# A change to a kernel

A Trainium2 kernel in raw Bass. Each change is traced through the code before it is run; then its result is given, and at the end why.

## The inputs

The reference program's inputs, by name, type and shape:

~~~text
L0_attn_x: float32 [2, 1024, 256]
L0_attn_W_qkv: float32 [768, 256]
L0_attn_b_qkv: float32 [768]
L0_attn_W_out: float32 [256, 256]
L0_attn_b_out: float32 [256]
L0_ffn_gate_w: float32 [16, 256]
L0_ffn_expert_up_w: float32 [16, 352, 256]
L0_ffn_expert_down_w: float32 [16, 256, 176]
L0_ffn_shared_up_w: float32 [704, 256]
L0_ffn_shared_down_w: float32 [256, 352]
L0_c: float32 [2, 256]
L0_wmod: float32 [256, 1536]
~~~

## The kernel

This version passes the check below. Parts that the changes do not touch are left out, as marked.

~~~python
from contextlib import ExitStack
import concourse.bass as bass
from concourse import mybir
F32 = mybir.dt.float32
BF16 = mybir.dt.bfloat16
ALU = mybir.AluOpType
ACT = mybir.ActivationFunctionType
AX = mybir.AxisListType
P = 128
B, S, H = 2, 1024, 256
NH, HD = 16, 16
T = B * S
KH = H // P
NT = T // P
CH = 512
NC = T // CH
TPC = CH // P
HG = 4
NG = NH // HG
NIT = B * NG
KT = S // P
EPS = 1e-5
SCALE = float(HD) ** -0.5
NEG = -1.0e30
F32R = mybir.dt.float32r
NE, EI = 16, 176
NGR, TOPG, TOPK = 4, 2, 4
EPG = NE // NGR
SI = 2 * EI
NSH = -(-SI // P)
NRT = NE * EI // P
NFT = NSH + NRT
WF = 2 * KH * P + H
CWRING = 2
CW_LAG = 4
WRING = 5
AHEAD = 2
assert NFT % WRING == 0 and NRT % CWRING == 0
CW_RUNS = [[(e, max(0, e * EI - i * P), min(P, (e + 1) * EI - i * P))
            for e in range(i * P // EI, ((i + 1) * P - 1) // EI + 1)] for i in range(NRT)]
def cw_count(i):
    return 16 * sum(len(CW_RUNS[k]) for k in range(i % CWRING, i + 1, CWRING))
ROUTE_STEPS = 24
SLOTS = 3
LAST_SLOT = (NIT - 1) % SLOTS
SLOT_ORDER = [i for i in range(SLOTS) if i != LAST_SLOT] + [LAST_SLOT]
EARLY_BYTES = 4 * (4 * KH * CH + 2 * CH + 2 * KH * 2 * H + 2 * KH * H + KH * 6 * H + 4 + H)
LATE_BYTES = 4 * (2 * KH * CH + TPC * H + B * KH * H + KH * NE + NE * NE + NGR * NGR
                  + TPC * (6 + 8 * NE + 3 * NGR + 2 * NGR * NGR + 2 * NE * NE)
                  + (CWRING + 1) * CH)
Q_PARTS = (0, 1, 2, 0, 1, 0)
K_PARTS = (0, 0, 0, 1, 1, 2)
NPR = len(Q_PARTS) * HD
NAUG = NPR + 3
STAGE_DMAS = S // CH + 1
PART_RUNS = (((0, 3, 0), (3, 2, 0), (5, 1, 0)), ((0, 3, 0), (3, 2, 1), (5, 1, 2)))
assert all(Q_PARTS[f + i] == p + i for f, n, p in PART_RUNS[0] for i in range(n))
assert all(K_PARTS[f + i] == p for f, n, p in PART_RUNS[1] for i in range(n))
ROWS = [(i, True, 0, (i + 1) * P) for i in range(TPC)]
for _i in range(TPC, KT):
    ROWS += [(_i, False, 0, CH), (_i, True, CH, (_i + 1) * P - CH)]
STEPS = [(qc, kt) for qc in range(S // CH) for kt in range(TPC * (qc + 1))]
NS = len(STEPS)
UNITS = len(ROWS) * HG
HEADS = NS * HG
EXP = 2
RING = 3
assert UNITS % RING == 0 and HEADS % RING == 0
assert len(ROWS) == NS
def on_diagonal(s):
    qc, kt = STEPS[s]
    return kt >= TPC * qc
EXTRA = 120
PRODUCTS_AFTER = HG - 1
def masked_before(s):
    return sum(HG // 2 for t in range(s) if on_diagonal(t))
NMASK = masked_before(NS)
def interleave():
    unit_cost = [w + 200 for _, _, _, w in ROWS for _ in range(HG)]
    head_cost = [CH - max(0, kt - TPC * qc) * P + EXTRA for qc, kt in STEPS for _ in range(HG)]
    order, u, units, heads = [], 0, 0, 0
    for p in range(HEADS):
        s = p // HG
        order.append(("scores", p))
        heads += head_cost[p]
        while u < UNITS and units * sum(head_cost) < heads * sum(unit_cost):
            order.append(("unit", u))
            units += unit_cost[u]
            u += 1
            if u == HG * TPC:
                order.append(("parts", 0))
        if p % HG == PRODUCTS_AFTER:
            order.append(("products", s - 1))
            if s == 1:
                order.append(("max", 1))
            if s == 3:
                order.append(("out", 1))
            if s == 6:
                order.append(("max", 0))
            if s == 8:
                order.append(("out", 0))
    assert u == UNITS and order.index(("parts", 0)) < order.index(("max", 0))
    return order
ORDER = interleave()
BACK = (7, 4)
LATE_PROJECT = (5, 7, 9, 11, 33, 35, 38, 41)
LATE_TURN, LATE_ROOT, LATE_TURN2 = (0, 7), 3, 5
M_ORDER = (0, 2, 1, 3)
QK_RING = 3
PER = 3
OVER = PER * (4 * KH + 4)
LN2_STEPS = 2 * TPC + 2
STATS_AT, AGGR_AT, ROOT_AT, NORM_AT = 1, 2, 3, 4
TURN2_AT = (6, 8)
LOGITS_AT = 10
SOFTMAX_AT, EXP_AT, ROUTE_AT = 11, 12, 13
TURNW_AT = NFT - 1
ROUTE_CUTS = (2, 5, 8, 11, 14, 15, 16, 17, 18, 19, 22, ROUTE_STEPS)
assert len(ROUTE_CUTS) == TURNW_AT - ROUTE_AT + 1
PROJECT = {}
for _c, _f in ((2, 12), (3, 18)):
    PROJECT.update({_f: [("turn", _c, 0)], _f + 1: [("turn", _c, 1)], _f + 2: [("project", _c, 0)],
                    _f + 4: [("project", _c, 1)]})
def LATE_BANK(c, i):
    return i if c < S // CH else 7
def program(nc, x, wqk, bqk, wv, bv, wout, bout, cT, wmod, wgate, wffn, qkd, cwd, out):
    with ExitStack() as ctx:
        scope = [ctx]
        def sb(name, shape, dt):
            return scope[-1].enter_context(nc.sbuf_tensor(name, shape, dt))
        def sem(name):
            return ctx.enter_context(nc.semaphore(name))
        X = sb("X", [P, NT, H], F32)
        Wo = sb("Wo", [P, KH, H], F32)
        Bo = sb("Bo", [P, H], F32)
        cS = sb("cS", [P, KH, B], F32)
        cE = sb("cE", [P, 3, KH, B], F32)
        modT = sb("modT", [P, 10, B], F32)
        gbS, gbN, gbA = (sb(n, [P, KH, B], F32) for n in ("gbS", "gbN", "gbA"))
        gate = sb("gate", [P, B, H], F32)
        gbias = sb("gbias", [P, B, H], F32)
        ident = sb("ident", [P, P], F32)
        identb = sb("identb", [P, P], BF16)
        mask = sb("mask", [P, P], BF16)
        stats = sb("stats", [P, NT, 6], F32)
        mv = sb("mv", [P, NT, 2], F32)
        vare, rvar, rstd = (sb(n, [P, NT], F32) for n in ("vare", "rvar", "rstd"))
        stats2 = sb("stats2", [P, TPC, 6], F32)
        mv2 = sb("mv2", [P, TPC, 2], F32)
        vare2, rvar2, rstd2 = (sb(n, [P, TPC], F32) for n in ("vare2", "rvar2", "rstd2"))
        modC = sb("modC", [P, 6, NC], F32)
        AP = sb("AP", [P, 2, 3, 4, CH], BF16)
        PT = [AP[:, i] for i in range(2)]
        A = AP[:, :, :, :, :].rearrange("p i a m c -> p (i a m c)").bitcast(F32)[:, 0:NIT * CH].rearrange(
            "p (q t n d) -> p q t n d", n=NIT, q=S // CH, t=TPC)
        OT = [sb(f"OT{i}", [P, CH], F32) for i in range(2)]
        mxA = sb("mxA", [P, KT, HG], F32)
        mxB = sb("mxB", [P, TPC, HG], F32)
        mr = sb("mr", [P, HG, TPC], F32)
        MP = sb("MP", [P, 3, HG, TPC], BF16)
        MT = [sb(f"MT{i}", [3 * HG * TPC, P], BF16) for i in range(2)]
        R = sb("R", [P, TPC, HG], F32)
        tick = sb("tick", [P, NMASK], F32)
        early = ctx.enter_context(ExitStack())
        scope.append(early)
        hh = [sb(f"hh{i}", [P, KH, CH], F32R) for i in range(2)]
        hl = [sb(f"hl{i}", [P, KH, CH], F32R) for i in range(2)]
        Rq = [sb(f"Rq{i}", [P, CH], F32) for i in range(2)]
        Wqkh, Wqkl = (sb(n, [P, KH, 2 * H], F32R) for n in ("Wqkh", "Wqkl"))
        Wvh, Wvl = (sb(n, [P, KH, H], F32R) for n in ("Wvh", "Wvl"))
        Wm = sb("Wm", [P, KH, 6 * H], F32)
        Bqk = sb("Bqk", [P, 4], F32)
        Bv = sb("Bv", [P, H], F32)
        scope.pop().close()
        AT = sb("AT", [P, KH, CH], F32)
        xm = sb("xm", [P, TPC, H], F32)
        hv = sb("hv", [P, KH, CH], F32)
        Wog = sb("Wog", [P, B, KH, H], F32)
        Wg = sb("Wg", [P, KH, NE], F32)
        lower = sb("lower", [P, NE, NE], F32)
        lowg = sb("lowg", [P, NGR, NGR], F32)
        cwT = sb("cwT", [NE, CH], F32)
        cwb = [sb(f"cwb{i}", [P, CH], F32) for i in range(CWRING)]
        rt = {name: sb("rt_" + name, [P, TPC] + shape, F32) for name, shape in (
            ("max", []), ("sum", []), ("rec", []), ("logit", [NE]), ("exp", [NE]), ("score", [NE]), ("group", [NGR]),
            ("ggt", [NGR, NGR]), ("geq", [NGR, NGR]), ("grank", [NGR]),
            ("gsel", [NGR]), ("kept", [NE]), ("masked", [NE]), ("gt", [NE, NE]), ("eq", [NE, NE]),
            ("rank", [NE]), ("w", [NE]), ("wsum", []), ("weps", []), ("wrec", []), ("cw", [NE]))}
        pad = EARLY_BYTES - LATE_BYTES
        if pad > 0:
            sb("room", [P, pad // 4], F32)
        scope.append(ctx.enter_context(ExitStack()))
        Vall = sb("Vall", [P, NIT, KT, HG, 32], F32)
        Qs, Ks, Vst = {}, {}, {}
        for i in SLOT_ORDER:
            Qs[i] = sb(f"Qs{i}", [P, S // CH, HG, CH], BF16)
            Ks[i] = sb(f"Ks{i}", [P, HG, S], BF16)
            Vst[i] = sb(f"Vst{i}", [P, KT, HG * 32], F32)
        Pr = [sb(f"Pr{i}", [P, 2, CH], F32) for i in range(4)]
        raw = Qs[2][:, :, :, :].rearrange("p a j c -> p (a j c)").bitcast(F32)
        Wqk = raw[:, 0:KH * 2 * H].rearrange("p (k n) -> p k n", k=KH)
        Wv = raw[:, KH * 2 * H:KH * 3 * H].rearrange("p (k n) -> p k n", k=KH)
        cB = raw[:, KH * 3 * H:KH * 3 * H + KH * B * P].rearrange("p (k b n) -> p k b n", k=KH, b=B)
        xn = [Pr[i][:, :, :].rearrange("p a (t h) -> p (a t) h", h=H) for i in range(2)]
        Fq = [Pr[2 + m // 2][:, m % 2, :] for m in range(4)]
        gsgn, gneg, gabs = (Vst[i][:, 0:KT // 2, :].rearrange("p k (b h) -> p (k b h)", b=1).rearrange(
            "p (b h) -> p b h", b=B) for i in range(3))
        scope.pop().close()
        Wr = [sb(f"Wr{i}", [P, WF], F32) for i in range(WRING)]
        Wh = [sb(f"Wh{i}", [P, WF], F32R) for i in range(WRING)]
        Wl = [sb(f"Wl{i}", [P, WF], F32R) for i in range(WRING)]
        Hh = sb("Hh", [P, NC, KH, CH], F32R)
        Hl = sb("Hl", [P, NC, KH, CH], F32R)
        sg = [sb(f"sg{i}", [P, CH], F32) for i in range(2)]
        su = [sb(f"su{i}", [P, CH], F32) for i in range(2)]
        sw = [sb(f"sw{i}", [P, CH], F32) for i in range(2)]
        ah = [sb(f"ah{i}", [P, CH], F32R) for i in range(2)]
        al = [sb(f"al{i}", [P, CH], F32R) for i in range(2)]
        Ys = sb("Ys", [P, KH, CH], F32)
        allb = [ctx.enter_context(nc.psum_tensor(f"bank{i}", [P, CH], F32))[:, :] for i in range(8)]
        mbank, ebank, pvb, tb = allb[0:RING], allb[RING:2 * RING], allb[6], allb[7]
        x_in = [sem(f"x_in{c}") for c in range(NC)]
        c_in = sem("c_in")
        mod_in = sem("mod_in")
        qk_in = sem("qk_in")
        v_in = sem("v_in")
        w_in = sem("w_in")
        ident_done = sem("ident_done")
        const_done = sem("const_done")
        negc_exp = sem("negc_exp")
        silu_c = sem("silu_c")
        mod_ps = sem("mod_ps")
        mod_read = sem("mod_read")
        gate_ps = sem("gate_ps")
        gate_step = sem("gate_step")
        modC_done = sem("modC_done")
        ln_step = sem("ln_step")
        rstd_done = sem("rstd_done")
        xn_ready = sem("xn_ready")
        xnT_ps = sem("xnT_ps")
        hT_ready = sem("hT_ready")
        hT_low = sem("hT_low")
        wsplit_hi = sem("wsplit_hi")
        wsplit_lo = sem("wsplit_lo")
        qk_ps = sem("qk_ps")
        qk_read = sem("qk_read")
        parts_done = [sem(f"parts_done{i}") for i in range(B)]
        split_step = sem("split_step")
        rest_done = sem("rest_done")
        round_done = sem("round_done")
        parts_out = [sem(f"parts_out{i}") for i in range(2)]
        v_ps = sem("v_ps")
        v_read = sem("v_read")
        staged_v = [sem(f"staged_v{i}") for i in range(SLOTS)]
        staged = [sem(f"staged{i}") for i in range(SLOTS)]
        m_ps = sem("m_ps")
        m_red = sem("m_red")
        mp_step = sem("mp_step")
        mpT_ps = sem("mpT_ps")
        t_read = sem("t_read")
        aug_in = [[sem(f"aug_in{i}_{h}") for h in range(2)] for i in range(SLOTS)]
        e_ps = sem("e_ps")
        exp_done = sem("exp_done")
        masked = sem("masked")
        pv_done = sem("pv_done")
        xg_ready = sem("xg_ready")
        ot_ready = sem("ot_ready")
        oT_ps = sem("oT_ps")
        rec_done = sem("rec_done")
        aT_ps = sem("aT_ps")
        aT_ready = sem("aT_ready")
        y_ps = sem("y_ps")
        xb_ready = sem("xb_ready")
        wog_done = sem("wog_done")
        x1_ready = sem("x1_ready")
        out_done = sem("out_done")
        fconst = sem("fconst")
        ln2_step = sem("ln2_step")
        rstd2_done = sem("rstd2_done")
        xm_ready = sem("xm_ready")
        wg_in = sem("wg_in")
        x2T_ps = sem("x2T_ps")
        h2_ready = sem("h2_ready")
        h2_hi = sem("h2_hi")
        h2_split = sem("h2_split")
        logit_ps = sem("logit_ps")
        rexp_done = sem("rexp_done")
        route_step = sem("route_step")
        cwT_ps = sem("cwT_ps")
        cwT_ready = sem("cwT_ready")
        w_raw = [sem(f"w_raw{i}") for i in range(WRING)]
        w_hi = sem("w_hi")
        w_lo = sem("w_lo")
        cw_out = sem("cw_out")
        cw_in = [sem(f"cw_in{i}") for i in range(CWRING)]
        silu_done = sem("silu_done")
        u_read = sem("u_read")
        u_ps = sem("u_ps")
        g_ps = sem("g_ps")
        hi_done = sem("hi_done")
        cwb_read = sem("cwb_read")
        a_ready = sem("a_ready")
        down_done = sem("down_done")
        y_read = sem("y_read")
        yT_ps = sem("yT_ps")
        fin_done = sem("fin_done")
        W_DMAS = 3
        N_CONST = 5 + SLOTS
        block = ctx.enter_context(nc.Block())
        def t_event(n, kind):
            last = isinstance(n, int) and n == NIT - 1
            return n * 4 + {"max1": 2, "out1": 3, "max0": 4, "out0": 4 if last else 5}[kind]
        def low_part(eng, ops, c):
            for k in range(KH):
                eng.wait_ge(hT_ready, 2 * (KH * c + k) + 2)
                ops.tensor_tensor(hl[c % 2][:, k, :], OT[k][:, :], hh[c % 2][:, k, :].bitcast(F32),
                                  ALU.subtract).then_inc(hT_low, 1)
        def aug(queue, slot, half):
            for part in range(3):
                queue.dma_start(
                    Qs[slot][NPR + part:NPR + part + 1, half, :, :].rearrange("o j (i q) -> o (j i) q", i=TPC),
                    MT[half][part * HG * TPC:(part + 1) * HG * TPC, :]
                ).then_inc(aug_in[slot][half], 16)
        def attention(body):
            def place(n, k=0):
                return lambda d=0: ((n + d) % SLOTS, k + (n + d) // SLOTS)
            def run(eng):
                body(-1, place(-1), True, False)
                body(0, place(0), True, False)
                with eng.Fori(0, (NIT - 2) // SLOTS) as k:
                    for j in range(SLOTS):
                        body(k * SLOTS + (1 + j), place(1 + j, k), False, False)
                body(NIT - 1, place(NIT - 1), False, True)
            return run
        def attention_loads(body):
            def run(eng):
                body(-1, 2, False)
                with eng.Fori(0, (NIT - 2) // SLOTS) as k:
                    for j in range(SLOTS):
                        body(k * SLOTS + j, j, True)
                for n in (NIT - 2, NIT - 1):
                    body(n, n % SLOTS, False)
            return run
        def chunks(body):
            def run(eng):
                body(0, True, False)
                with eng.Fori(1, NC - 1) as c:
                    body(c, False, False)
                body(NC - 1, False, True)
            return run
        @block.sync
        def _(sp):
            def load_x(c):
                sp.dma_start(X[:, c * TPC:(c + 1) * TPC, :],
                             x[c * CH:(c + 1) * CH, :].rearrange("(t p) h -> p t h", p=P)).then_inc(x_in[c], 16)
# ... lines 356 to 368 left out
            def write_parts(c):
                for i in range(4):
                    write_tile(c, i)
            def write_tile(c, i):
                b, half, m = c // (S // CH), c % (S // CH), M_ORDER[i]
                sp.wait_ge(parts_done[b], 4 * half + i + 1)
                rows = qkd[m // KH, b, (m % KH) * P:(m % KH + 1) * P, :, half * CH:(half + 1) * CH]
                for first, count, part in PART_RUNS[m // KH]:
                    src = PT[c % 2][:, part:part + 1, m, :].broadcast_to([P, count, CH]) if m // KH else (
                        PT[c % 2][:, part:part + count, m, :])
                    sp.dma_start(rows[:, first:first + count, :], src).then_inc(parts_out[c % 2], 16)
            def stage(n, slot):
                q, k = (qkd[t].rearrange("b (g j d) i s -> (b g) (d i) j s", g=NG, j=HG)[bass.ds(n, 1)].rearrange(
                    "a d j s -> (a d) j s") for t in range(2))
                for half in range(S // CH):
                    sp.dma_start(Qs[slot][0:NPR, half, :, :], q[:, :, half * CH:(half + 1) * CH]).then_inc(staged[slot], 16)
                sp.dma_start(Ks[slot][0:NPR, :, :], k).then_inc(staged[slot], 16)
            def stage_values(n, slot):
                sp.dma_start(Vst[slot][:, :, :],
                             Vall[:, bass.ds(n, 1), :, :, :].rearrange("p a k j d -> p (a k) (j d)")).then_inc(staged_v[slot], 16)
# ... lines 389 to 440 left out
            def spread(c, f):
                i = f - NSH
                if i < 0:
                    return
                if not (isinstance(c, int) and c == 0 and i < CWRING):
                    sp.wait_ge(cwb_read, c * NRT + (i - CWRING + 1))
                for e, lo, hi in CW_RUNS[i]:
                    sp.dma_start(cwb[i % CWRING][lo:hi, :],
                                 cwd[e:e + 1, bass.ds(c * CH, CH)].broadcast_to([hi - lo, CH])).then_inc(cw_in[i % CWRING], 16)
            def store(c):
                sp.wait_ge(fin_done, c * 2 + 2)
                sp.dma_start(out[bass.ds(c * CH, CH), :].rearrange("(t p) h -> p t h", p=P),
                             X[:, bass.ds(c * TPC, TPC), :]).then_inc(out_done, 16)
# ... lines 454 to 542 left out
            def ffn(c):
                for f in range(NFT):
                    r = f % WRING
                    pool.wait_ge(w_hi, c * NFT + (f + 1))
                    if not (isinstance(c, int) and c == 0 and f < WRING):
                        pool.wait_ge(down_done, c * NFT + (f - WRING + 1))
                    nc.gpsimd.tensor_tensor(Wl[r][:, :], Wr[r][:, :], Wh[r][:, :].bitcast(F32), ALU.subtract).then_inc(w_lo, 1)
# ... lines 550 to 555 left out
        def _(act):
            act.wait_ge(c_in, 16)
            nc.scalar.activation(cE[:, 0], cS[:, :, :], ACT.Exp, scale=-1.0).then_inc(negc_exp, 1)
            def root_first(c):
                act.wait_ge(ln_step, LN2_STEPS * (c + 1))
                cols = slice(c * TPC, (c + 1) * TPC)
                nc.scalar.activation(rstd[:, cols], rvar[:, cols], ACT.Sqrt).then_inc(rstd_done, 1)
# ... lines 563 to 583 left out
            def round_tile(c, i):
                act.wait_ge(rest_done, 4 * (c % (S // CH)) + i + 1)
                nc.scalar.activation(PT[c % 2][:, 1, M_ORDER[i], :], Rq[i % 2][:, :], ACT.Copy).then_inc(round_done, 1)
# ... lines 587 to 606 left out
            def evict(o, qc):
                act.wait_ge(pv_done, (o - qc) * (NS // 2) + (TPC if qc == 0 else NS))
                if not (isinstance(o, int) and o < 2):
                    act.wait_ge(oT_ps, o - 1)
                nc.scalar.activation(OT[qc][:, :], pvb, ACT.Copy).then_inc(ot_ready, 1)
            def split_weights(c, f):
                r = f % WRING
                act.wait_ge(w_raw[r], c * (16 * (NFT // WRING)) + 16 * (f // WRING + 1))
                if not (isinstance(c, int) and c == 0 and f < WRING):
                    act.wait_ge(down_done, c * NFT + (f - WRING + 1))
                nc.scalar.activation(Wh[r][:, :], Wr[r][:, :], ACT.Copy).then_inc(w_hi, 1)
            def copy_out(c, k):
                act.wait_ge(aT_ps, KH * c + k + 1)
                if c:
                    act.wait_ge(y_ps, 2 * c)
                nc.scalar.activation(AT[:, k, :], allb[LATE_BANK(c, k)], ACT.Copy).then_inc(aT_ready, 1)
            def root(q):
                act.wait_ge(ln2_step, q * LN2_STEPS + LN2_STEPS)
                nc.scalar.activation(rstd2[:, :], rvar2[:, :], ACT.Sqrt).then_inc(rstd2_done, 1)
            def shift(q, k, bank):
                act.wait_ge(x2T_ps, q * KH + (k + 1))
                if isinstance(q, int) and q == 0:
                    act.wait_ge(modC_done, 4)
                else:
                    act.wait_ge(h2_split, q * KH)
                    act.wait_ge(logit_ps, q)
                nc.scalar.activation(hv[:, k, :], bank, ACT.Identity, scale=modC[:, 2 + k, bass.ds(q, 1)],
                                     bias=modC[:, k, bass.ds(q, 1)]).then_inc(h2_ready, 1)
            def exponential(q):
                act.wait_ge(route_step, q * ROUTE_STEPS + 2)
                nc.scalar.activation(rt["exp"][:, :, :], rt["logit"][:, :, :], ACT.Exp).then_inc(rexp_done, 1)
            def late(s):
                for c, at in enumerate(LATE_TURN):
                    if s == at:
                        for k in range(KH):
                            copy_out(c, k)
                if s == LATE_ROOT:
                    root(0)
                if s == LATE_TURN2:
                    for k in range(KH):
                        shift(0, k, allb[k])
                if s == LATE_TURN2 + 1:
                    exponential(0)
                if s >= NS - AHEAD:
# ... lines 651 to 678 left out
            def scale_out(c):
                act.wait_ge(down_done, c * NFT + NFT)
                if not (isinstance(c, int) and c == 0):
                    act.wait_ge(yT_ps, c * 2)
                for k in range(KH):
                    nc.scalar.activation(Ys[:, k, :], allb[5 + k], ACT.Copy,
                                         scale=modC[:, 4 + k, bass.ds(c, 1)]).then_inc(y_read, 1)
# ... lines 686 to 729 left out
            def normalise_tokens(c, dst):
                for t in range(c * TPC, (c + 1) * TPC):
                    nc.vector.tensor_scalar(dst[:, t - c * TPC, :], X[:, t, :], mv[:, t, 0:1], rstd[:, t:t + 1],
                                            ALU.subtract, ALU.mult).then_inc(xn_ready, 1)
# ... lines 734 to 742 left out
            def read_mod(n, bank):
                nc.vector.tensor_copy(modT[:, 4 * n:4 * n + 2, :],
                                      bank[:, 8 * n:8 * n + 4].rearrange("p (m b) -> p m b", b=B)).then_inc(mod_read, 1)
                nc.vector.tensor_scalar(modT[:, 4 * n + 2:4 * n + 4, :],
                                        bank[:, 8 * n + 4:8 * n + 8].rearrange("p (m b) -> p m b", b=B),
                                        1.0, None, ALU.add).then_inc(mod_read, 1)
            def row_maximum(n, u):
                i, diag, _, w = ROWS[u // HG]
                j = u % HG
                dve.wait_ge(m_ps, n * UNITS + (u + 1))
                dst = mxA[:, i, j:j + 1] if diag else mxB[:, i - TPC, j:j + 1]
                nc.vector.tensor_reduce(dst, mbank[u % RING][:, 0:w], AX.X, ALU.max).then_inc(m_red, 1)
# ... lines 755 to 758 left out
            def normalise_chunk(c):
                if c >= 2:
                    dve.wait_ge(xnT_ps, KH * (c - 1))
                dve.wait_ge(rstd_done, c + 1)
                normalise_tokens(c, xn[c % 2])
            low_part(dve, nc.vector, 0)
            def split_tile(c, i):
                m, k = M_ORDER[i], 4 * c + i
                dve.wait_ge(qk_read, 2 * k + 2)
                if k >= 2:
                    dve.wait_ge(parts_done[0], k - 1)
                nc.vector.tensor_tensor(Rq[i % 2][:, :], Fq[m], PT[c % 2][:, 0, m, :], ALU.subtract).then_inc(split_step, 1)
                dve.wait_ge(split_step, 2 * k + 1)
                nc.vector.tensor_copy(PT[c % 2][:, 1, m, :], Rq[i % 2][:, :]).then_inc(split_step, 1)
                dve.wait_ge(split_step, 2 * k + 2)
                nc.vector.tensor_tensor(PT[c % 2][:, 2, m, :], Rq[i % 2][:, :], PT[c % 2][:, 1, m, :],
                                        ALU.subtract).then_inc(parts_done[0], 1)
# ... lines 776 to 844 left out
            def max_copy(n, half, before):
                dve.wait_ge(mpT_ps, n * 2 + (half + 1))
                if before is not None:
                    dve.wait_ge(aug_in[before[0]][half], before[1] * 48 + 48)
                nc.vector.tensor_copy(MT[half][:, :], tb.bitcast(BF16)[0:3 * HG * TPC, 0:P]).then_inc(
                    t_read, 2 if before is None else 1)
            def normalise(o, n, qc):
                ps = tb.rearrange("p (t j d) -> p t j d", t=TPC, j=HG)
                dve.wait_ge(oT_ps, o + 1)
                nc.vector.reciprocal(R[:, :, :], ps[:, :, :, HD]).then_inc(rec_done, 1)
                dve.wait_ge(rec_done, o + 1)
                dst = A[:, qc, :, bass.ds(n, 1), :].rearrange("p t a (j d) -> p (t a) j d", j=HG)
                nc.vector.tensor_tensor(dst, ps[:, :, :, 0:HD],
                                        R[:, :, :].unsqueeze(3).broadcast_to([P, TPC, HG, HD]), ALU.mult).then_inc(t_read, 1)
            def residual(c, i):
                if c == 0 and i == 0:
                    dve.wait_ge(xb_ready, B)
                t = X[:, c * TPC + 2 * i:c * TPC + 2 * i + 2, :]
                nc.vector.tensor_tensor(t, t, gbias[:, c // (S // CH), :].unsqueeze(1).broadcast_to([P, 2, H]),
                                        ALU.add).then_inc(xg_ready, 1)
                dve.wait_ge(xg_ready, 2 * c + i + 1)
                dve.wait_ge(y_ps, 2 * c + i + 1)
                nc.vector.tensor_tensor(t, t, allb[LATE_BANK(c, i)].rearrange("p (t h) -> p t h", h=H),
                                        ALU.add).then_inc(x1_ready, 1)
            def tile_of(q, t):
                return X[:, bass.ds(q * TPC + t, 1), :].rearrange("p a h -> p (a h)")
            def statistics(q):
                if isinstance(q, int):
                    dve.wait_ge(x1_ready, 2 * q + 2)
                else:
                    dve.wait_ge(x1_ready, 2 * NC)
                for t in range(TPC):
                    nc.vector.bn_stats(stats2[:, t, :], tile_of(q, t)).then_inc(ln2_step, 1)
            def averages(q):
                k = q * LN2_STEPS
                if isinstance(q, int) and q == 0:
                    dve.wait_ge(ln2_step, TPC)
                for t in range(TPC):
                    nc.vector.bn_aggr(mv2[:, t, :], stats2[:, t, :]).then_inc(ln2_step, 1)
                dve.wait_ge(ln2_step, k + 2 * TPC)
                nc.vector.tensor_scalar(vare2[:, :], mv2[:, :, 1], EPS, None, ALU.add).then_inc(ln2_step, 1)
                dve.wait_ge(ln2_step, k + (2 * TPC + 1))
                nc.vector.reciprocal(rvar2[:, :], vare2[:, :]).then_inc(ln2_step, 1)
            def second_norm(q):
                dve.wait_ge(rstd2_done, q + 1)
                for t in range(TPC):
                    nc.vector.tensor_scalar(xm[:, t, :], tile_of(q, t), mv2[:, t, 0:1], rstd2[:, t:t + 1],
                                            ALU.subtract, ALU.mult).then_inc(xm_ready, 1)
            def split(q, k):
                dve.wait_ge(h2_ready, q * KH + (k + 1))
                hi, lo = (h[:, bass.ds(q, 1), k, :].rearrange("p a t -> p (a t)") for h in (Hh, Hl))
                nc.vector.tensor_copy(hi, hv[:, k, :]).then_inc(h2_hi, 1)
                dve.wait_ge(h2_hi, q * KH + (k + 1))
                nc.vector.tensor_tensor(lo, hv[:, k, :], hi.bitcast(F32), ALU.subtract).then_inc(h2_split, 1)
# ... lines 899 to 902 left out
                def step(op, *args, **kw):
                    if lo <= did[0] < hi:
                        if did[0] == 0:
                            dve.wait_ge(logit_ps, c + 1)
                        if did[0] == 2:
                            dve.wait_ge(rexp_done, c + 1)
                        if did[0] or not (isinstance(c, int) and c == 0):
                            dve.wait_ge(route_step, c * ROUTE_STEPS + did[0])
                        op(*args, **kw).then_inc(route_step, 1)
                    did[0] += 1
                def wide(ap, n):
                    return ap.unsqueeze(3).broadcast_to([P, TPC, ap.shape[2], n])
                def each(ap, n):
                    return ap.unsqueeze(2).broadcast_to([P, TPC, n])
                def other(ap):
                    n = ap.shape[2]
                    return ap.unsqueeze(2).broadcast_to([P, TPC, n, n])
# ... lines 920 to 952 left out
            def copy_weights(q, bank):
                dve.wait_ge(cwT_ps, q + 1)
                if not (isinstance(q, int) and q == 0):
                    dve.wait_ge(cw_out, q * 16)
                nc.vector.tensor_copy(cwT[:, :], bank[0:NE, 0:CH]).then_inc(cwT_ready, 1)
# ... lines 958 to 1006 left out
            def finish(c, half):
                dve.wait_ge(yT_ps, c * 2 + (half + 1))
                t = X[:, bass.ds(c * TPC + 2 * half, 2), :]
                nc.vector.tensor_tensor(t, allb[BACK[half]].rearrange("p (t h) -> p t h", h=H), t, ALU.add).then_inc(fin_done, 1)
# ... lines 1011 to 1065 left out
        def _(pe):
            def modulation(ms, n0, bank):
                for n, m in enumerate(ms):
                    for k in range(KH):
                        ins = nc.tensor.matmul(bank[:, (n0 + n) * B:(n0 + n + 1) * B], Wm[:, k, m * P:(m + 1) * P],
                                               cS[:, k, :], start=(k == 0), stop=(k == KH - 1))
                ins.then_inc(mod_ps, 1)
            def gate_rows():
                for b in range(B):
                    for k in range(KH):
                        ins = nc.tensor.matmul(allb[0][:, b * H:(b + 1) * H], cB[:, k, b, :],
                                               Wm[:, k, 2 * H:3 * H], start=(k == 0), stop=(k == KH - 1))
                ins.then_inc(gate_ps, 1)
            def turn(c):
                for k in range(KH):
                    n = KH * c + k
                    pe.wait_ge(xn_ready, TPC * (c + 1))
                    if n >= KH:
                        pe.wait_ge(hT_ready, 2 * (n - KH + 1))
                    for t in range(TPC):
                        ins = nc.tensor.transpose(allb[k][:, t * P:(t + 1) * P], xn[c % 2][:, t, k * P:(k + 1) * P], ident[:, :])
                    ins.then_inc(xnT_ps, 1)
            def score_unit(n, slot, u):
                i, diag, k0, w = ROWS[u // HG]
                j = u % HG
                if not (isinstance(n, int) and n == 0 and u < RING):
                    pe.wait_ge(m_red, n * UNITS + (u - RING + 1))
                if diag:
                    nc.tensor.matmul(mbank[u % RING][:, w - P:w], identb[:, :], mask[:, :], start=True, stop=False,
                                     skip_group_check=True)
                nc.tensor.matmul(mbank[u % RING][:, 0:w], Qs[slot][0:NPR, i // TPC, j, (i % TPC) * P:(i % TPC + 1) * P],
                                 Ks[slot][0:NPR, j, k0:k0 + w], start=not diag, stop=True,
                                 skip_group_check=True).then_inc(m_ps, 1)
# ... lines 1099 to 1152 left out
            def turn_max_waits(n, half, event):
                pe.wait_ge(mp_step, n * 9 + (9 if half else 4))
                if event is not None:
                    pe.wait_ge(t_read, event)
            def turn_max():
                nc.tensor.transpose(tb.bitcast(BF16)[0:3 * HG * TPC, 0:P],
                                    MP[:, :, :, :].rearrange("p a j i -> p (a j i)"), identb[:, :]).then_inc(mpT_ps, 1)
            def turn_out(o, qc, event):
                pe.wait_ge(ot_ready, o + 1)
                pe.wait_ge(t_read, event)
                for t in range(TPC):
                    ins = nc.tensor.transpose(tb[:, t * P:(t + 1) * P], OT[qc][:, t * P:(t + 1) * P], ident[:, :])
                ins.then_inc(oT_ps, 1)
# ... lines 1166 to 1180 left out
            def scores(n, slot, turn, p):
                s, j = p // HG, p % HG
                qc, kt = STEPS[s]
                q0 = max(0, kt - TPC * qc) * P
                if kt == 0 and j == 0:
                    pe.wait_ge(aug_in[slot][qc], turn * 48 + 48)
                if not (isinstance(n, int) and n == 0 and p < RING):
                    pe.wait_ge(exp_done, n * (EXP * HEADS) + EXP * (p - RING + 1))
                nc.tensor.matmul(ebank[p % RING][:, 0:CH - q0], Ks[slot][0:NAUG, j, kt * P:(kt + 1) * P],
                                 Qs[slot][0:NAUG, qc, j, q0:CH], start=True, stop=True).then_inc(e_ps, 1)
            def turn_attention(c, k):
                b, qc = c // (S // CH), c % (S // CH)
                for t in range(TPC):
                    src = A[:, qc, t, b * NG + 2 * k:b * NG + 2 * k + 2, :].rearrange("p g d -> p (g d)")
                    ins = nc.tensor.transpose(allb[LATE_BANK(c, k)][:, t * P:(t + 1) * P], src, ident[:, :])
                ins.then_inc(aT_ps, 1)
            def project(c, i, tiles=(0, 1)):
                pe.wait_ge(aT_ready, KH * (c + 1))
                if c == 0 and i == 0:
                    pe.wait_ge(wog_done, B * KH)
                for u in tiles:
                    t = 2 * i + u
                    for k in range(KH):
                        ins = nc.tensor.matmul(allb[LATE_BANK(c, i)][:, u * H:(u + 1) * H], AT[:, k, t * P:(t + 1) * P],
                                               Wog[:, c // (S // CH), k, :], start=(k == 0), stop=(k == KH - 1))
                if 1 in tiles:
                    ins.then_inc(y_ps, 1)
            def turn2(q, k, bank):
                pe.wait_ge(xm_ready, q * TPC + TPC)
                for t in range(TPC):
                    ins = nc.tensor.transpose(bank[:, t * P:(t + 1) * P], xm[:, t, k * P:(k + 1) * P], ident[:, :])
                ins.then_inc(x2T_ps, 1)
            def logits(q, bank):
                pe.wait_ge(h2_ready, q * KH + KH)
                for t in range(TPC):
                    for k in range(KH):
                        ins = nc.tensor.matmul(bank[:, t * NE:(t + 1) * NE], hv[:, k, t * P:(t + 1) * P],
                                               Wg[:, k, :], start=(k == 0), stop=(k == KH - 1))
                ins.then_inc(logit_ps, 1)
            def turn_weights(q, bank):
                pe.wait_ge(route_step, q * ROUTE_STEPS + ROUTE_STEPS)
                for t in range(TPC):
                    ins = nc.tensor.transpose(bank[0:NE, t * P:(t + 1) * P], rt["cw"][:, t, :], ident[:, :])
                ins.then_inc(cwT_ps, 1)
            def late(p):
                s, j = p // HG, p % HG
                if p == 0:
                    pe.wait_ge(m_red, NIT * UNITS)
                for c, at in enumerate(LATE_TURN):
                    if s == at and j < KH:
                        if c and j == 0:
                            pe.wait_ge(route_step, 2)
                        turn_attention(c, j)
                if p in LATE_PROJECT:
                    piece = LATE_PROJECT.index(p)
                    project(piece // TPC, piece % TPC // 2, (piece % 2,))
                if s == LATE_TURN2 and j < KH:
                    turn2(0, j, allb[j])
                if s == LATE_TURN2 + 1 and j == 0:
                    pe.wait_ge(wg_in, 16)
                    logits(0, allb[0])
# ... lines 1242 to 1289 left out
                        def part(h):
                            return h[:, bass.ds(c, 1), k, :].rearrange("p a t -> p (a t)")
# ... lines 1292 to 1310 left out
            def turn_back(c, half):
                pe.wait_ge(y_read, c * 2 + 2)
                if half == 0:
                    if not (isinstance(c, int) and c == NC - 1):
                        pe.wait_ge(cwT_ready, c + 2)
                elif not (isinstance(c, int) and c == 0):
                    pe.wait_ge(fin_done, c * 2)
                for t in range(2):
                    for m in range(KH):
                        ins = nc.tensor.transpose(allb[BACK[half]][:, t * H + m * P:t * H + (m + 1) * P],
                                                  Ys[:, m, (2 * half + t) * P:(2 * half + t + 1) * P], ident[:, :])
                ins.then_inc(yT_ps, 1)
# ... lines 1323 to 1372 left out
def kernel(**inputs):
# ... lines 1374 to 1376 left out
    def kmajor(w):
        w = np.asarray(w).T
        return np.ascontiguousarray(w.reshape(w.shape[0] // 128, 128, w.shape[1]).transpose(1, 0, 2))
# ... lines 1380 to 1395 left out
    def tiles(gate, upw, downw):
        n = -(-gate.shape[0] // 128)
        room = ((0, n * 128 - gate.shape[0]), (0, 0))
        g, u, d = (np.pad(a, room).reshape(n, 128, 256) for a in (gate, upw, downw.T))
        g, u = (a.reshape(n, 128, 2, 128).transpose(0, 3, 2, 1).reshape(n, 128, 256) for a in (g, u))
        return np.concatenate([g, u, d], axis=2)
# ... lines 1402 to 1407 left out
    for name, a in arrays.items():
        a = np.ascontiguousarray(a)
        maps["in_" + name] = a
        args.append(nc.dram_tensor("in_" + name, a.shape, mybir.dt.from_np(a.dtype), kind="ExternalInput").ap())
    args.append(nc.dram_tensor("qk_parts", (2, B, H, len(Q_PARTS), S), BF16, kind="Internal").ap())
    args.append(nc.dram_tensor("routing_weights", (NE, T), F32, kind="Internal").ap())
    args.append(nc.dram_tensor("out", (T, H), F32, kind="ExternalOutput").ap())
# ... lines 1415 to 1418 left out
~~~

## The check

Each version is built for the chip and then run in the instruction-level simulator with its race detector on. The run must end, and the outputs must be finite and agree with the reference within bounds. A version can fail by a data race, a semaphore race, a deadlock, NaN or inf, wrong values, a read of memory that it has not written, or a refusal by the build. The simulator fills memory that was never written with NaN and refuses most reads of bytes that still belong to an earlier tile.

## Change 1, to the kernel above

~~~diff
--- before.py
+++ after.py
@@ -104,7 +104,7 @@
 ORDER = interleave()
 BACK = (7, 4)
 LATE_PROJECT = (5, 7, 9, 11, 33, 35, 38, 41)
-LATE_TURN, LATE_ROOT, LATE_TURN2 = (0, 7), 3, 5
+LATE_TURN, LATE_ROOT, LATE_TURN2 = (0, 7), 4, 6
 M_ORDER = (0, 2, 1, 3)
 QK_RING = 3
 PER = 3
~~~

### Trace

1. The diff has one hunk and one line. `LATE_TURN` stays `(0, 7)`. `LATE_ROOT` goes from 3 to 4, which moves `root(0)` on the ScalarE queue (`rvar2`, `rstd2`, `ln2_step`, `rstd2_done`). `LATE_TURN2` goes from 5 to 6, which moves `turn2(0, j, allb[j])` and `logits(0, allb[0])` on the TensorE queue, and `shift(0, k, allb[k])` and `exponential(0)` on the ScalarE queue. The banks are `allb[0]` and `allb[1]`. The semaphores are `xm_ready`, `x2T_ps`, `modC_done`, `h2_ready`, `wg_in`, `logit_ps`, `rexp_done` and `route_step`. No shape or allocation changes.

2. Constants: S=1024 and CH=512, so `STEPS` holds 4 + 8 = 12 entries, NS=12, HG=4 and HEADS=48. In `late(p)`, s = p // 4 and j = p % 4. Step 6 is p = 24..27, and step 7 is p = 28..31. `LATE_PROJECT` puts chunk 0 at p = 5, 7, 9, 11 and chunk 1 at 33, 35, 38, 41.

3. `root(0)` at s == 4: it waits `ln2_step` >= 0 + 10 and increments `rstd2_done`. Its reader, `second_norm(0)`, waits `rstd2_done` >= 1. The wait counts are not tied to the step number, and ScalarE still issues root before shift (4 before 6). This move only delays the value.

4. `turn2(0, j, allb[j])` at s == 6: p = 24 and 25 wait `xm_ready` >= 4, then write banks 0 and 1. Are those banks still in use by chunk 0? `LATE_BANK(0, i)` is i, so banks 0 and 1 held the projections from p = 5..11. `statistics(0)` waits `x1_ready` >= 2, which follows the residual reads of both banks, and `xm` comes after those statistics. So the `xm_ready` wait covers the overwrite.

5. `shift(0, k, allb[k])` at s == 6 waits `x2T_ps` >= k + 1 and `modC_done` >= 4, then increments `h2_ready`. Its turns were queued on TensorE at p = 24, 25, with no dependence on anything at step 7. This one can proceed.

6. Step 7 on TensorE is the new meeting point, because `LATE_TURN2 + 1` is now 7, equal to `LATE_TURN[1]`. At p = 28 (s=7, j=0), the body of `late` runs in this order:
   - The `LATE_TURN` loop: c=1, at=7 matches, and since `c and j == 0`, `pe.wait_ge(route_step, 2)` is issued, followed by `turn_attention(1, 0)`.
   - p = 28 is not in `LATE_PROJECT`.
   - `s == LATE_TURN2 + 1 and j == 0`: `pe.wait_ge(wg_in, 16)`, then `logits(0, allb[0])`, which ends in `.then_inc(logit_ps, 1)`.
   Before the change, logits came at p = 24, ahead of that wait.

7. Can `route_step` reach 2 without `logits(0)`? The printed increment is in `step`: `op(*args, **kw).then_inc(route_step, 1)`. For c = 0, `did[0] == 0` first executes `dve.wait_ge(logit_ps, c + 1)`, so `logit_ps` >= 1. The next step waits `route_step` >= 1. Thus the value 2 needs `logit_ps` at 1. The body of `route` is partly left out, but this wait is printed and precedes the first increment.

8. Can `logit_ps` reach 1 elsewhere first? `logits` is its only printed producer, and the call for q = 0 is the one in `late`, standing after the wait on the same TensorE program. The wait is in the instruction stream of that engine: the Trainium skill's architecture page gives each engine its own instruction stream, synchronised with the others only through semaphores. TensorE's pull-ahead covers LDWEIGHTS only, with matmuls staying in program order, so the logits cannot pass the turn that waits. The cycle is closed: TensorE waits on `route_step` 2, VectorE waits on `logit_ps` 1, and the increment stands behind TensorE's wait.

9. ScalarE at s == 7: `late(s)` runs `copy_out(1, k)` before `exponential(0)`. `copy_out(1, 0)` waits `aT_ps` >= 3, which comes from `turn_attention(1, 0)`, itself blocked at p = 28. Its second wait, `y_ps` >= 2, is met by the projections at p = 7 and 11. So ScalarE also stops. Alone this reordering would be harmless: `exponential(0)` waits `route_step` >= 2, and `turn_attention(1, 0)` needs the same count.

10. The remaining lines of `late` on ScalarE and of the FFN part are left out; none of them can supply `logit_ps` ahead of the p = 28 wait on the printed dependence.

11. Weighing: steps 3 to 5 show safe delays. Steps 6 to 8 show a circular wait fixed by program order, so it occurs on every schedule and before any output is stored. The forecast is that TensorE stops at p = 28 with VectorE waiting for the logits, reported as a deadlock.

Verdict before the run: it deadlocks (chance of passing: 2 in 100).

### Result

The version deadlocked.

~~~text
DeadlockException: Deadlock detected!
simulate(): machine quiescent with 27 timeline(s) still parked — deadlock:
  core 0 I-1207: parked on SemWait { wait: SyncWait { sync_type: semaphore, id: 155, ant_name: Some("exp_done"), wait_mode: sem_ge_imm, wait_value: Some(740), wait_reg: None }, receive_overhead_ns: 35 }
  core 0 I-2542: parked on SemWait { wait: SyncWait { sync_type: semaphore, id: 154, ant_name: Some("e_ps"), wait_mode: sem_ge_imm, wait_value: Some(366), wait_reg: None }, receive_overhead_ns: 4 }
  core 0 I-319: parked on SemWait { wait: SyncWait { sync_type: semaphore, id: 188, ant_name: Some("w_hi"), wait_mode: sem_ge_imm, wait_value: Some(1), wait_reg: None }, receive_overhead_ns: 0 }
[cut]
~~~

## Trying a fix

Steps 6 to 8 name the fault. With n=7, `e_ps` 366 asks for `scores` p=29, behind the parked p=28; `exp_done` 740 needs head 33; `w_hi` 1 needs `split_weights`, likely later. The message is cut. The repair must issue `logits` before TensorE's `route_step` wait.

~~~diff
--- before.py
+++ after.py
@@ -1227,4 +1227,7 @@
                 if p == 0:
                     pe.wait_ge(m_red, NIT * UNITS)
+                if s == LATE_TURN2 + 1 and j == 0:
+                    pe.wait_ge(wg_in, 16)
+                    logits(0, allb[0])
                 for c, at in enumerate(LATE_TURN):
                     if s == at and j < KH:
@@ -1237,7 +1240,4 @@
                 if s == LATE_TURN2 and j < KH:
                     turn2(0, j, allb[j])
-                if s == LATE_TURN2 + 1 and j == 0:
-                    pe.wait_ge(wg_in, 16)
-                    logits(0, allb[0])
             def body(n, at, first, last):
                 if isinstance(n, int) and n == -1:
~~~

At p=28 `logits` now precedes the wait, so VectorE can raise `route_step` to 2 without `exponential(0)`. `turn_attention(1, 0)` still overwrites bank 0 only after that count, and no semaphore total or allocation changes. On ScalarE, `copy_out(1, k)` then gets its turns and `exponential(0)` follows. The remaining risk is a left-out VectorE line tied to the moved steps; the preserved order of the bank's users outweighs it. Chance of passing: 90 in 100.

The patched version passed the check.

The run confirms that `logits(0, allb[0])` ahead of the wait ends the deadlock, with both moved constants kept; the patched version was not run on a chip. The logits and the wait now share p = 28; in the kernel before change 1, at least the scores of p = 25 to 27 stood between them. An assertion that `LATE_TURN2 + 1` is at most `LATE_TURN[1]` could guard the constants, since a still later step would close the cycle again.

## Why change 1 failed

A wait must not stand, on one engine's stream, before an instruction without which its count cannot be reached. The rule comes from the code, with the Trainium skill's architecture page on separate streams joined only by semaphores. Before the change, step 6 for the logits and step 7 for the turn kept that order, whatever the order inside `late`. Deleting the wait would be no repair, since both calls write bank 0. A chip would hang too.

The trace in hindsight. The forecast was right by the true cause. Steps 6 to 8 decided it.

Step 9 is likely false in "So ScalarE also stops", taken as a stop in `copy_out(1, 0)`: the value 3 is right and `turn_attention(1, 0)` is blocked, but the message has an engine, likely ScalarE, parked on `e_ps` for the score of p = 29, so it had likely not reached that `copy_out`. Where ScalarE calls `late` is left out, so that step rested on a guess.

Its remark that the new order on ScalarE is harmless alone is borne out: the patched version keeps `copy_out(1, k)` before `exponential(0)` and passes. No second fault showed.

To carry over. When a schedule constant moves a call to or past a step that another constant uses, write out the order of both calls on that engine, and check that no wait in the earlier one needs a value that the later call produces.
